# A change to a kernel

A Trainium2 kernel in raw Bass. Each change is traced through the code before it is run; then its result is given, and at the end why.

## The inputs

From the reference program:

~~~python
kernel_name = 'mk_sandwich_d1_jaxref_r8_e04fa8'
_drawn_inputs = setup_inputs
def setup_inputs(seed: int=0):
    np.random.seed(seed)
    _w = jnp.asarray
    def _L0_attn_setup():
        import jax, jax.numpy as jnp
        import numpy as np
        DIM = 256
        HIDDEN = 256
        HEADS = 4
        HD = HIDDEN // HEADS
        EPS = 1e-06
        BATCH = 4
        SEQ = 256
        key = jax.random.key(seed)
        k0, k1, k2, k3 = jax.random.split(key, 4)
        s = 0.02
        x = jax.random.normal(k0, (BATCH, SEQ, DIM), dtype=jnp.float32)
        W_in = jax.random.normal(k1, (HIDDEN, DIM), dtype=jnp.float32) * s
        W_gate = jax.random.normal(k2, (4 * HIDDEN, HIDDEN), dtype=jnp.float32) * s
        b_gate = jnp.zeros((4 * HIDDEN,), dtype=jnp.float32)
        rms_w = jnp.ones((HD,), dtype=jnp.float32)
        W_out = jax.random.normal(k3, (DIM, HIDDEN), dtype=jnp.float32) * s
        return {'x': x, 'W_in': W_in, 'W_gate': W_gate, 'b_gate': b_gate, 'rms_w': rms_w, 'W_out': W_out}
    _L0_attn_in = _L0_attn_setup()
    def _L0_ffn_setup():
        import jax, jax.numpy as jnp
        import numpy as np
        ALPHA = 1.702
        LIMIT = 7.0
        TOP_K = 4
        B, S, H = (1, 128, 256)
        E, D = (16, 256)
        key = jax.random.key(seed)
        ks = jax.random.split(key, 7)
        s = 0.02
        return {'hidden_states': jax.random.normal(ks[0], (B, S, H), dtype=jnp.float32), 'router_weight': jax.random.normal(ks[1], (E, H), dtype=jnp.float32) * s, 'router_bias': jax.random.normal(ks[2], (E,), dtype=jnp.float32) * s, 'gate_up_proj': jax.random.normal(ks[3], (E, H, 2 * D), dtype=jnp.float32) * s, 'gate_up_proj_bias': jax.random.normal(ks[4], (E, 2 * D), dtype=jnp.float32) * s, 'down_proj': jax.random.normal(ks[5], (E, D, H), dtype=jnp.float32) * s, 'down_proj_bias': jax.random.normal(ks[6], (E, H), dtype=jnp.float32) * s}
    _L0_ffn_in = _L0_ffn_setup()
    _d = {'L0_attn_x': _L0_attn_in['x'], 'L0_attn_W_in': _L0_attn_in['W_in'], 'L0_attn_W_gate': _L0_attn_in['W_gate'], 'L0_attn_b_gate': _L0_attn_in['b_gate'], 'L0_attn_rms_w': _L0_attn_in['rms_w'], 'L0_attn_W_out': _L0_attn_in['W_out'], 'L0_ffn_router_weight': _L0_ffn_in['router_weight'], 'L0_ffn_router_bias': _L0_ffn_in['router_bias'], 'L0_ffn_gate_up_proj': _L0_ffn_in['gate_up_proj'], 'L0_ffn_gate_up_proj_bias': _L0_ffn_in['gate_up_proj_bias'], 'L0_ffn_down_proj': _L0_ffn_in['down_proj'], 'L0_ffn_down_proj_bias': _L0_ffn_in['down_proj_bias']}
    _x0 = _d['L0_attn_x']
    _d['L0_attn_x'] = jax.random.normal(jax.random.fold_in(jax.random.key(seed), 1), (16, 256, 256), dtype=_x0.dtype)
    del _x0
    return _d
def setup_inputs(seed=0):
    import zlib
    import numpy as np
    out = dict(_drawn_inputs(seed))
    spreads = {'L0_attn_b_gate': (0.0, 0.1), 'L0_attn_rms_w': (1.0, 0.2)}
    factors = {}
    for name, (base, spread) in spreads.items():
        noise = np.random.default_rng([zlib.crc32(name.encode()), seed]).standard_normal(out[name].shape)
        drawn = base * np.exp(spread * noise) if base else spread * noise
        out[name] = jnp.asarray(drawn.astype(out[name].dtype))
    for name, factor in factors.items():
        out[name] = (out[name] * factor).astype(out[name].dtype)
    return out
~~~

## The kernel

This version passes the check below. Parts that the changes do not touch are left out, as marked.

~~~python
import concourse.bass as bass
from concourse import mybir
from contextlib import ExitStack
import numpy as np
P = 128
BATCH, SEQ, DIM = 16, 256, 256
TOKENS = BATCH * SEQ
HEADS, HD = 4, 64
PAIRS = 2
KT = DIM // P
BLK = 512
BT = BLK // P
NBLK = TOKENS // BLK
NTILE = TOKENS // P
GATES = 4 * DIM
CHUNKS = GATES // P
E, TOPK, FF = 16, 4, 256
ROW = DIM + 2 * E
REGION = TOKENS + P
PAD0 = E * REGION
ZROWS = TOKENS * TOPK
TILES = -(-(ZROWS + E * (P - 1)) // P)
UN = 4
TURNS = -(-TILES // UN)
TILES = TURNS * UN
LIMIT, ALPHA = 7.0, 1.702
LN_EPS, RMS_EPS = 1e-5, 1e-6
MAGIC = float(0x5F3759DF)
PART = 1024
PARTS_GU, PARTS_DN = E * KT * 2 * FF // PART, E * KT * DIM // PART
PARTS = PARTS_GU + PARTS_DN
LATE = 6
EARLY_SPLIT = 6
X_BITS, A_BITS = 11, 9
PER_TURN = 96
C_IDENT, C_HALF, C_IOTA, C_BASE, C_DEST, C_SEL = 0, 128, 130, 146, 162, 178
C_TILE = C_SEL + 8 * P
C_TRI16 = C_TILE + TILES
C_PAD = C_TRI16 + E
C_DUMP = C_PAD + ROW
C_LEN = C_DUMP + UN
B_TRI, B_ONE, B_PICK = 0, 128, 256
B_LEN = B_PICK + E * P
def constants():
    c = np.zeros((P, C_LEN), np.float32)
    p = np.arange(P)
    c[:, C_IDENT:C_IDENT + P] = np.eye(P)
    c[:, C_HALF:C_HALF + 2] = (p[:, None] // HD) == np.arange(2)
    c[:, C_IOTA:C_IOTA + E] = np.arange(E)
    c[:, C_BASE:C_BASE + E] = np.arange(E) * REGION
    c[:, C_DEST:C_DEST + BT * TOPK] = (TOPK * (P * np.arange(BT)[None, :, None] + p[:, None, None])
                                       + np.arange(TOPK)).reshape(P, -1)
    for j in range(BT):
        for q in range(PAIRS):
            for half in range(2):
                lo = C_SEL + (j * PAIRS + q) * P + half * HD
                c[j * HEADS + 2 * q + half, lo:lo + HD] = 1.0
    c[:, C_TILE:C_TILE + TILES] = np.arange(TILES)
    c[:E, C_TRI16:C_TRI16 + E] = np.arange(E)[:, None] <= np.arange(E)
    c[:, C_PAD + DIM:C_PAD + DIM + E] = 2 * ZROWS
    c[:, C_DUMP:C_DUMP + UN] = ZROWS + P * np.arange(UN) + p[:, None]
    b = np.zeros((P, B_LEN), np.float32)
    b[:, B_TRI:B_TRI + P] = p[:, None] < p
    b[:, B_ONE:B_ONE + P] = 1.0
    for e in range(E):
        for part in range(3):
            b[32 * part + e, B_PICK + e * P:B_PICK + (e + 1) * P] = 1.0
    return c, b
class Link:
    def __init__(self, eng, sem):
        self.eng, self.sem, self.n, self.turn = eng, sem, 0, 0
    def __call__(self, ins, apart=False):
        ins.then_inc(self.sem, 1)
        self.n += 1
        self.eng.wait_ge(self.sem, self.n + self.turn)
        if apart:
            self.eng.nop(nofuse=True)
    def send(self, ins):
        ins.then_inc(self.sem, 1)
        self.n += 1
        return self.n + self.turn
    def wait(self, count):
        self.eng.wait_ge(self.sem, count)
    def start(self, i, per):
        self.turn, self.per, self.first = i * per, per, self.n
    def stop(self, turns):
        assert self.n - self.first == self.per, (self.n - self.first, self.per)
        self.n, self.turn = self.first + self.per * turns, 0
def build(nc, x, w_in, w_gate, b_gate, rms_w, w_out, w_router, b_router, w_gu, b_gu, w_dn, b_dn,
# ... lines 90 to 92 left out
    ALU = mybir.AluOpType
    ACT = mybir.ActivationFunctionType
    AX = mybir.AxisListType.X
    ds = bass.ds
    ctx = ExitStack()
    with ctx:
        def sb(name, shape, dt=f32):
            return ctx.enter_context(nc.sbuf_tensor(name, shape, dt))
        def sem(name):
            return ctx.enter_context(nc.semaphore(name))
        routed = nc.dram_tensor("routed", [PAD0 + P, ROW], f32, kind="Internal").ap()
        expert_out = nc.dram_tensor("expert_out", [ZROWS + UN * P, DIM], f32, kind="Internal").ap()
        X = sb("X", [P, NTILE, DIM])
        W = sb("W", [P, (PARTS + 2) * PART])
        K = sb("K", [P, C_LEN])
        KB = sb("KB", [P, B_LEN], bf16)
# ... lines 109 to 111 left out
        Bdn = sb("Bdn", [E, DIM])
        tab_row = sb("tab_row", [1, TILES], i32)
        tab_e = sb("tab_e", [1, TILES], i32)
        tab_pad = sb("tab_pad", [1, E], i32)
        small = sb("small", [P, 1024])
        arena = sb("arena", [P, 12080])
        PS = ctx.enter_context(nc.psum_tensor("PS", [P, 8, 512], f32))
# ... lines 119 to 123 left out
        def cut(n, parts=P):
            lo = at[0]
            at[0] += n
            assert at[0] <= 12080
            return arena[0:parts, lo:lo + n]
# ... lines 129 to 146 left out
        xh, xl, ah, al = [[cut(DIM // 2).bitcast(f16).rearrange("p (k t) -> p k t", k=KT) for _ in range(2)]
                          for _ in range(4)]
        gate = [cut(FF) for _ in range(2)]
        up = [cut(FF) for _ in range(2)]
        sg = [cut(FF) for _ in range(2)]
        glu = [cut(FF) for _ in range(2)]
        act_ = [cut(FF) for _ in range(2)]
# ... lines 154 to 166 left out
        def tiny(n, dt=f32, parts=P):
            lo = sat[0]
            sat[0] += n
            assert sat[0] <= 1024
            v = small[0:parts, lo:lo + n]
            return v if dt == f32 else v.bitcast(dt)
# ... lines 173 to 205 left out
        before = sb("before", [P, E], bf16)
        mstep = sb("mstep", [P, E])
        ended = xT[0:E, 0, 0:TILES]
        rowf = xT[0:1, 1, 0:TILES]
        s_const, s_w, s_moe, s_gate = sem("s_const"), sem("s_w"), sem("s_moe"), sem("s_gate")
        s_late, squared, peak_ready, peak_mm = sem("s_late"), sem("squared"), sem("peak_ready"), sem("peak_mm")
# ... lines 212 to 225 left out
        slot_ready = sem("slot_ready")
        rows_sent = [sem(f"rows_sent{b}") for b in range(2)]
        rows_free = sem("rows_free")
        v_link = sem("v_link")
        cnt_mm, nt_ready, end_mm, cmp_ready = sem("cnt_mm"), sem("nt_ready"), sem("end_mm"), sem("cmp_ready")
        tab_mm, tab_ready, pad_sent = sem("tab_mm"), sem("tab_ready"), sem("pad_sent")
        xg_in = [sem(f"xg_in{u}") for u in range(UN)]
        tr_mm, xh_ready, xl_ready, gu_mm = sem("tr_mm"), sem("xh_ready"), sem("xl_ready"), sem("gu_mm")
        gate_ready, sg_ready, act_ready = sem("gate_ready"), sem("sg_ready"), sem("act_ready")
        aT_mm, ah_ready, al_ready, y2_mm = sem("aT_mm"), sem("ah_ready"), sem("al_ready"), sem("y2_mm")
        y2_ready = sem("y2_ready")
        dst_copied, dst_ready = sem("dst_copied"), sem("dst_ready")
        y_sent = [sem(f"y_sent{u}") for u in range(UN)]
        z_in = [sem(f"z_in{u}") for u in range(4)]
        zs_ready, zs_free = sem("zs_ready"), sem("zs_free")
        zz_ready, zz_free = sem("zz_ready"), sem("zz_free")
        sT_mm, sT_ready = sem("sT_mm"), sem("sT_ready")
        rz_ready, yz_ready, yo_ready = sem("rz_ready"), sem("yz_ready"), sem("yo_ready")
        out_sent, ws_ready = sem("out_sent"), sem("ws_ready")
        block = ctx.enter_context(nc.Block())
        x_v = x.rearrange("(n p) d -> p n d", p=P)
        out_v = out.rearrange("(n p) d -> p n d", p=P)
        def steps(eng, step, link=None, per=0):
            step(0, 0), step(1, 1)
            turns = (NBLK - 3) // 2
            with eng.Fori(0, turns) as i:
                if link:
                    link.start(i, per)
                step(2 * i + 2, 2, i)
                step(2 * i + 3, 3, i)
            if link:
                link.stop(turns)
            for s in range(2 + 2 * turns, NBLK + 2):
                step(s, s)
        def experts(eng, first, n):
            _, values = nc.values_load_multi_w_load_instructions(
                tab_e[0:1, ds(first, n)], engines=[eng], min_val=0, max_val=E - 1,
                skip_runtime_bounds_check_because="the table holds counts, capped at the last expert")
            return values
        def tiles(eng, step, link=None, per=0, name=None):
            def run(first, lo, hi, at, i=None):
                known = experts(name, at, min(hi, TILES) - first) if name else None
                for uj in range(lo, hi):
                    j = uj if i is None else UN * i + uj
                    if name:
                        step(j, uj, i, known[uj - first] if uj - first < len(known) else None,
                             known[uj - 3 - first] if uj - 3 >= first else None)
                    else:
                        step(j, uj, i)
            run(0, 0, UN + 2, 0)
            with eng.Fori(0, TURNS - 2) as i:
                if link:
                    link.start(i, per)
                run(UN - 1, UN + 2, 2 * UN + 2, UN * i + (UN - 1), i)
            if link:
                link.stop(TURNS - 2)
            run(TILES - 5, TILES - 2, TILES + 3, TILES - 5)
        def source(c):
            return W[:, ds((c + 2) * PART, PART)]
        def halves(c, down):
            both = W16[:, ds(c * (2 * PART), 2 * PART)].rearrange("p (e h x) -> p h e x", e=2 if down else 1, h=2)
            return both[:, 0, :, :], both[:, 1, :, :]
        def on(s0, lag):
            return 0 <= s0 - lag < NBLK
        @block.sync
        def _(sp):
            sp.sem_inc(rows_free, 2)
            sp.sem_inc(low_done, 2)
            sp.sem_inc(squared, 1)
            sp.sem_inc(zs_free, 2)
            sp.sem_inc(zz_free, 2)
            sp.sem_inc(y2_ready, 2)
            sp.sem_inc(yz_ready, 2)
            def load_x(b):
                sp.dma_start(X[:, BT * b:BT * (b + 1), :], x_v[:, BT * b:BT * (b + 1), :]).then_inc(s_x[b % 2], 16)
            sp.dma_start(WiT, w_in).then_inc(s_gate, 16)
            sp.dma_start(WgT, w_gate).then_inc(s_gate, 16)
            load_x(0)
            sp.dma_start(K[:, :], cst).then_inc(s_const, 16)
            load_x(1)
            sp.dma_start(KBf, cstb).then_inc(s_const, 16)
            sp.dma_start(WoT, w_out).then_inc(s_w, 16)
            sp.dma_start(WrT, w_router).then_inc(s_w, 16)
            sp.dma_start(bG, b_gate).then_inc(s_w, 16)
            sp.dma_start(rmsw, rms_w).then_inc(s_w, 16)
            sp.dma_start(bR, b_router).then_inc(s_w, 16)
            for b in range(2, NBLK):
                sp.wait_ge(s_x[b % 2], 16 * (b // 2))
                load_x(b)
            sp.dma_start(Bdn[:, :], b_dn).then_inc(s_moe, 16)
            sp.wait_ge(kb_ready, 1)
            def load_weights(lo, hi, done):
                w, first = (w_gu, 0) if lo < PARTS_GU else (w_dn, PARTS_GU)
                sp.dma_start(W[:, (lo + 2) * PART:(hi + 2) * PART],
                             w[:, (lo - first) * PART:(hi - first) * PART]).then_inc(done, 16)
            for c in range(0, PARTS - LATE, 2):
                load_weights(c, c + 2, s_moe)
            sp.wait_ge(bias_zero, 1)
            for part in range(3):
                sp.dma_start(bias_src[32 * part:32 * part + E, :], b_gu).then_inc(bias_in, 16)
            sp.wait_ge(before_ready, NBLK + 1)
            for c in range(PARTS - LATE, PARTS, 2):
                load_weights(c, c + 2, s_late)
            sp.wait_ge(tab_ready, 1)
            pad = K[:, C_PAD:C_PAD + ROW]
            for e in range(E):
                first = sp.value_load(tab_pad[0:1, e:e + 1], min_val=e * REGION, max_val=e * REGION + TOKENS)
                sp.dma_start(routed[ds(first, P), :], pad).then_inc(pad_sent, 16)
            sp.dma_start(routed[PAD0:PAD0 + P, :], pad).then_inc(pad_sent, 16)
            sp.wait_ge(pad_sent, 16 * (E + 1))
            for b in range(2):
                sp.wait_ge(rows_sent[b], 16 * BT * TOPK * NBLK // 2)
            def load_tile(j, u):
                r = sp.value_load(tab_row[0:1, ds(j, 1)], min_val=0, max_val=PAD0)
                sp.dma_start(xg[u], routed[ds(r, P), :]).then_inc(xg_in[u], 16)
# ... lines 341 to 350 left out
            def load_z(n, u):
                sp.dma_start(zin[u], z_v[ds(n, 1), :, :, :].rearrange("n p k d -> (n p) k d")).then_inc(z_in[u], 16)
# ... lines 353 to 360 left out
        def _(pe):
# ... lines 362 to 369 left out
            def transposes_x(t):
                pe.wait_ge(xn_ready, t + 1)
                for k in range(KT):
                    for j in range(BT):
                        last = nc.tensor.transpose(PS[:, k, j * P:(j + 1) * P], xn[:, j, k * P:(k + 1) * P], ident)
                    last.then_inc(xT_mm, 1)
            def gates(t, c, first):
                if c == 0:
                    pe.wait_ge(xT_ready, 2 * t + 2)
                if first or c >= 2:
                    pe.wait_ge(gate_act, 8 * t + (c - 1))
                for k in range(KT):
                    last = mm(PS[:, 2 + c % 2, :], WcT[:, k, c * P:(c + 1) * P], xT[:, k, :],
                              start=(k == 0), stop=(k == KT - 1))
                last.then_inc(gate_mm, 1)
            def mean_square(t):
                pe.wait_ge(csq_ready, t + 1)
                for j in range(BT):
                    for q in range(PAIRS):
                        last = mm(PS[:, 6, HEADS * j + 2 * q:HEADS * j + 2 * q + 2], csq[:, q, j * P:(j + 1) * P],
                                  K[:, C_HALF:C_HALF + 2], start=True, stop=True)
                last.then_inc(ms_mm, 1)
            def rms_transpose(t):
                pe.wait_ge(rms_ready, t + 1)
                nc.tensor.transpose(PS[0:BT * HEADS, 6, P:2 * P], rs[:, BT:BT + BT * HEADS], ident).then_inc(rT_mm, 1)
            def rms_spread(t, later):
                pe.wait_ge(rT_ready, t + 1)
                if later:
                    pe.wait_ge(yn_ready, t)
                for q in range(PAIRS):
                    for j in range(BT):
                        lo = C_SEL + (j * PAIRS + q) * P
                        last = mm(PS[:, 4 + q, j * P:(j + 1) * P], K[0:BT * HEADS, lo:lo + P], rT,
                                  start=True, stop=True)
                last.then_inc(rb_mm, 1)
            def out_product(t):
                pe.wait_ge(h_ready, t + 1)
                for j in range(BT):
                    for q in range(PAIRS):
                        last = mm(PS[:, 4 + j // 2, (j % 2) * DIM:(j % 2 + 1) * DIM], hT[:, q, j * P:(j + 1) * P],
                                  WoT[:, q, :], start=(q == 0), stop=(q == PAIRS - 1))
                last.then_inc(y_mm, 1)
            def transposes_x2(t, rw):
                pe.wait_ge(x2_ready, t + 1)
                for k in range(KT):
                    for j in range(BT):
                        last = nc.tensor.transpose(PS[:, k, j * P:(j + 1) * P], rw[:, j, k * P:(k + 1) * P], ident)
                    last.then_inc(x2T_mm, 1)
            def logits(t):
                pe.wait_ge(x2T_ready, 2 * t + 2)
                for j in range(BT):
                    for k in range(KT):
                        last = mm(PS[:, 7, E * j:E * (j + 1)], x2T[:, k, j * P:(j + 1) * P], WrT[:, k, :],
                                  start=(k == 0), stop=(k == KT - 1))
                last.then_inc(log_mm, 1)
            def ranks(t):
                pe.wait_ge(chosen_ready, t + 1)
                pe.wait_ge(before_ready, t + 1)
                R = PS[:, 7, 256:256 + BT * E].rearrange("p (j e) -> p j e", e=E)
# ... lines 429 to 435 left out
            def peaks(which):
                pe.wait_ge(peak_ready, which + 1)
                nc.tensor.transpose(PS[:, 6, which * P:(which + 1) * P], spread[which], ident).then_inc(peak_mm, 1)
            def step(s, s0, i=None):
# ... lines 440 to 442 left out
                for c in range(CHUNKS):
                    if new:
                        gates(s, c, s0 > 0)
                    if c == 2 and mid:
                        mean_square(s - 1)
                    if c == 3 and mid:
                        rms_transpose(s - 1)
                    if c == 4 and mid:
                        rms_spread(s - 1, s0 > 1)
                    if c == 4 and old:
                        transposes_x2(s - 2, rows[s0 % 2])
                    if c == 5 and old:
                        logits(s - 2)
                    if c == 5 and mid:
                        out_product(s - 1)
                    if c == 6 and old:
                        ranks(s - 2)
                if on(s0, -1):
# ... lines 461 to 463 left out
            pe.wait_ge(wc_copy, 4)
            transposes_x(0)
            pe.wait_ge(kb_ready, 1)
            steps(pe, step)
            pe.wait_ge(before_ready, NBLK + 1)
            mm(PS[0:1, 0, 0:E], KB[:, B_ONE:B_ONE + 1], before[:, :], start=True, stop=True)
            mm(PS[0:E, 1, 0:1], before[:, :], KB[:, B_ONE:B_ONE + 1], start=True, stop=True).then_inc(cnt_mm, 1)
            pe.wait_ge(nt_ready, 1)
            mm(PS[0:E, 2, 0:1], K[0:E, C_TRI16:C_TRI16 + E], nt_col, start=True, stop=True).then_inc(end_mm, 1)
            pe.wait_ge(cmp_ready, 1)
            mm(PS[0:1, 3, 0:TILES], K[0:E, C_TRI16 + E - 1:C_TRI16 + E], ended, start=True, stop=True)
            mm(PS[0:1, 4, 0:TILES], dl_col, ended, start=True, stop=True).then_inc(tab_mm, 1)
            pe.wait_ge(tab_ready, 1)
            peaks(1)
            pe.wait_ge(bias_done, 1)
            pe.wait_ge(low_done, PARTS + 2)
            def tile_transposes(j, uj, i):
                pe.wait_ge(xg_in[uj % UN], 16 * (uj // UN + 1) if i is None else 16 * i + 16 * (uj // UN + 1))
                for k in range(KT):
                    last = nc.tensor.transpose(PS[:, uj % 2, k * P:(k + 1) * P],
                                               xg[uj % UN][:, k * P:(k + 1) * P], ident)
                last.then_inc(tr_mm, 1)
            def gate_up(j, uj, e):
                acc = PS[:, 2 + uj % 2, :]
                mm(acc, KB[:, ds(e * P + B_PICK, P)], bias_gu[:, :], start=True, stop=False)
                pe.wait_ge(xh_ready, j + 1)
                pe.wait_ge(xl_ready, j + 1)
                w = W16[:, ds(e * (2 * PART), 2 * PART)]
                for k in range(KT):
                    hi, lo = [w[:, h * PART + k * 2 * FF:h * PART + (k + 1) * 2 * FF] for h in range(2)]
                    mm(acc, xh[uj % 2][:, k, :], hi, start=False, stop=False)
                    mm(acc, xh[uj % 2][:, k, :], lo, start=False, stop=False)
                    last = mm(acc, xl[uj % 2][:, k, :], hi, start=False, stop=(k == KT - 1))
                last.then_inc(gu_mm, 1)
            def act_transposes(j, uj):
                pe.wait_ge(act_ready, j + 1)
                for k in range(KT):
                    last = nc.tensor.transpose(PS[:, 4 + uj % 2, k * P:(k + 1) * P],
                                               act_[uj % 2][:, k * P:(k + 1) * P], ident)
                last.then_inc(aT_mm, 1)
            def down(j, uj, e):
                pe.wait_ge(y2_ready, j + 1)
                pe.wait_ge(ah_ready, j + 1)
                pe.wait_ge(al_ready, j + 1)
                acc = PS[:, 6 + uj % 2, 0:DIM]
                w = W16[:, ds(e * PART + PARTS_GU * 2 * PART, PART)]
                for k in range(KT):
                    hi, lo = [w[:, h * PART // 2 + k * DIM:h * PART // 2 + (k + 1) * DIM] for h in range(2)]
                    mm(acc, ah[uj % 2][:, k, :], hi, start=(k == 0), stop=False)
                    mm(acc, ah[uj % 2][:, k, :], lo, start=False, stop=False)
                    last = mm(acc, al[uj % 2][:, k, :], hi, start=False, stop=(k == KT - 1))
                last.then_inc(y2_mm, 1)
            def tile_step(j, uj, i, new, old):
                running = i is not None
                if uj == 0:
                    tile_transposes(0, 0, None)
                if uj >= 2 and (running or j - 2 < TILES):
                    act_transposes(j - 2, uj - 2)
                if running or j + 1 < TILES:
                    tile_transposes(j + 1, uj + 1, i)
                if uj >= 3:
                    down(j - 3, uj - 3, old)
                if running or j < TILES:
                    gate_up(j, uj, new)
            tiles(pe, tile_step, name=mybir.EngineType.PE)
            def transpose_weights(g, b):
                pe.wait_ge(ws_ready, g + 1)
                for u in range(BT):
                    last = nc.tensor.transpose(PS[0:E, b, u * P:(u + 1) * P], ws[b][:, u, :], ident)
                last.then_inc(sT_mm, 1)
            def combine(g, b, more=True):
                pe.wait_ge(sT_ready, g + 1)
                pe.wait_ge(yz_ready, g + 1)
                for h in range(2):
                    for u in range(2):
                        mm(PS[:, 2 + 2 * b + h, u * DIM:(u + 1) * DIM], sT[b][:, (2 * h + u) * P:(2 * h + u + 1) * P],
                           Bdn[:, :], start=(u == 0), stop=False)
                if more:
                    transpose_weights(g + 1, 1 - b)
                for h in range(2):
                    pe.wait_ge(zz_ready, 2 * g + (h + 1))
                    mm(PS[:, 2 + 2 * b + h, :], ident, zz[h], start=False, stop=True).then_inc(zz_free, 1)
            transpose_weights(0, 0)
            with pe.Fori(0, NBLK // 2 - 1) as i:
                for b in range(2):
                    combine(2 * i + b, b)
            combine(NBLK - 2, 0)
            combine(NBLK - 1, 1, False)
        @block.scalar
        def _(act):
            def copy(o, i, **kw):
                return nc.scalar.activation(o, i, ACT.Copy, **kw)
            for n in range(2):
                for m in range(KT):
                    act.wait_ge(wc_mm, 2 * n + m + 1)
                    copy(WcT[:, m, n * 512:(n + 1) * 512], PS[:, 2 * n + m, :]).then_inc(wc_copy, 1)
            def evac_x(t):
                for k in range(KT):
                    act.wait_ge(xT_mm, 2 * t + (k + 1))
                    copy(xT[:, k, :], PS[:, k, :]).then_inc(xT_ready, 1)
            def gate_chunk(t, c, s0):
                kind, q = c // 2, c % 2
                if c == 0 and s0 >= 1:
                    act.wait_ge(cell_ready, t)
                if c == 6 and s0 >= 2:
                    act.wait_ge(h_ready, t - 1)
                act.wait_ge(gate_mm, 8 * t + (c + 1))
                nc.scalar.activation((g_c, g_i, g_f, g_o[s0 % 2])[kind][:, q, :], PS[:, 2 + c % 2, :],
                                     ACT.Exp if kind == 1 else ACT.Tanh, bias=bG[:, c:c + 1],
                                     scale=1.0 if kind < 2 else 0.5).then_inc(gate_act, 1)
                if c == 5:
                    act.wait_ge(gate_act, 8 * t + 6)
                    copy(g_f, g_f, bias=0.5, scale=0.5).then_inc(f_ready, 1)
            def norm_x(t):
                for j in range(BT):
                    n = ds(BT * t + j, 1)
                    last = nc.scalar.activation(xn[:, j, :], X[:, n, :].rearrange("p n d -> p (n d)"), ACT.Identity,
                                                bias=mr1[:, n], scale=r1[:, n])
                last.then_inc(xn_ready, 1)
            def norm_x1(t, par):
                act.wait_ge(r3_ready, t + 1)
                act.wait_ge(rows_free, t + 1)
                for j in range(BT):
                    last = nc.scalar.activation(rows[par][:, j, 0:DIM],
                                                X[:, ds(BT * t + j, 1), :].rearrange("p n d -> p (n d)"),
                                                ACT.Identity, bias=mr3[:, j:j + 1], scale=rs[:, j:j + 1])
                last.then_inc(x2_ready, 1)
            def square(t, par, later):
                act.wait_ge(cell_ready, t + 1)
                if later:
                    act.wait_ge(ms_mm, t)
                nc.scalar.activation(csq, cell[par], ACT.Square).then_inc(csq_ready, 1)
            def rms_row(t):
                act.wait_ge(rT_mm, t + 1)
                copy(rT, PS[0:BT * HEADS, 6, P:2 * P]).then_inc(rT_ready, 1)
            def tanh_c(t):
                act.wait_ge(cn_ready, t + 1)
                nc.scalar.activation(cn, cn, ACT.Tanh, scale=rmsw).then_inc(tanh_ready, 1)
            def norm_y(t):
                act.wait_ge(r2_ready, t + 1)
                for j in range(BT):
                    last = nc.scalar.activation(yn[:, j, :], PS[:, 4 + j // 2, (j % 2) * DIM:(j % 2 + 1) * DIM],
                                                ACT.Identity, bias=mr2[:, j:j + 1], scale=r2[:, j:j + 1])
                last.then_inc(yn_ready, 1)
            def evac_x2(t):
                for k in range(KT):
                    act.wait_ge(x2T_mm, 2 * t + (k + 1))
                    copy(x2T[:, k, :], PS[:, k, :]).then_inc(x2T_ready, 1)
            def weights_exp(t):
                act.wait_ge(wdiff, t + 1)
                nc.scalar.activation(wexp, wexp, ACT.Exp).then_inc(wexp_ready, 1)
            def squares(c):
                act.wait_ge(squared, c + 1)
                nc.scalar.activation(junk, source(c), ACT.Square, accum_out=ssq[:, ds(c, 1)]).then_inc(squared, 1)
            def high(c, down):
                act.wait_ge(low_done, c + 1)
                hi, lo = halves(c, down)
                nc.scalar.activation(hi, source(c).rearrange("p (e x) -> p e x", e=2 if down else 1), ACT.Copy,
                                     scale=w_scale[down]).then_inc(high_done, 1)
            def step(s, s0, i=None):
                new, mid, old = on(s0, 0), on(s0, 1), on(s0, 2)
                if s0 == NBLK + 1:
                    act.wait_ge(scale_ready, 1)
                    for c in range(EARLY_SPLIT):
                        high(c, 0)
                for c in range(CHUNKS):
                    if c == 1 and mid:
                        square(s - 1, (s0 - 1) % 2, s0 > 1)
                    if new:
                        gate_chunk(s, c, s0)
                    if i is not None and c in (0, 2, 6, 7):
                        if s0 == 2 and c == 0:
                            act.wait_ge(s_moe, 16 * (1 + (PARTS - LATE) // 2))
                        squares(4 * s + ((0, 2, 6, 7).index(c) - 8))
                    if c == 3 and mid:
                        rms_row(s - 1)
                    if c == 3 and old:
                        norm_x1(s - 2, s0 % 2)
                    if c == 4 and mid:
                        tanh_c(s - 1)
                    if c == 4 and old:
                        evac_x2(s - 2)
                    if c == 5 and on(s0, -1):
                        if s0 == 0:
                            act.wait_ge(r1_ready, 2)
                        norm_x(s + 1)
                    if c == 5 and old:
                        weights_exp(s - 2)
                if on(s0, -1):
                    evac_x(s + 1)
                if mid:
                    norm_y(s - 1)
                if s0 == 6:
                    for c in range(PARTS_GU, PARTS - LATE):
                        squares(c)
            act.wait_ge(r1_ready, 1)
            norm_x(0)
            evac_x(0)
            act.wait_ge(half_b, 1)
            steps(act, step)
            with act.Fori(EARLY_SPLIT, PARTS_GU) as i:
                high(i, 0)
            act.wait_ge(s_late, 16 * LATE // 2)
            for c in range(PARTS - LATE, PARTS):
                squares(c)
            act.wait_ge(scale_ready, 2)
            with act.Fori(PARTS_GU, PARTS) as i:
                high(i, 1)
            def evac_tile(j, uj):
                act.wait_ge(tr_mm, j + 1)
                copy(xh[uj % 2], PS[:, uj % 2, 0:DIM].rearrange("p (k t) -> p k t", k=KT),
                     scale=float(2 ** X_BITS)).then_inc(xh_ready, 1)
            def tile_step(j, uj, i=None):
                running = i is not None
                if uj == 0:
                    evac_tile(0, 0)
                if uj >= 2 and (running or j - 2 < TILES):
                    act.wait_ge(aT_mm, j - 1)
                    copy(ah[uj % 2], PS[:, 4 + uj % 2, 0:FF].rearrange("p (k t) -> p k t", k=KT),
                         scale=act_scale).then_inc(ah_ready, 1)
                if running or j + 1 < TILES:
                    evac_tile(j + 1, uj + 1)
                if uj >= 3:
                    u = (uj - 3) % UN
                    act.wait_ge(dst_ready, j - 2)
                    if uj - 3 >= UN:
                        turn = (uj - 3) // UN
                        act.wait_ge(y_sent[u], 16 * i + 16 * turn if running else 16 * turn)
                    act.wait_ge(y2_mm, j - 2)
                    copy(yb[u], PS[:, 6 + (uj + 1) % 2, 0:DIM], scale=wgt[u]).then_inc(y2_ready, 1)
                if running or j < TILES:
                    act.wait_ge(gate_ready, j + 1)
                    nc.scalar.activation(sg[uj % 2], gate[uj % 2], ACT.Tanh, scale=ALPHA / 2).then_inc(sg_ready, 1)
            tiles(act, tile_step)
            for u in range(UN):
                act.wait_ge(y_sent[u], 16 * TURNS)
            def store(g):
                act.wait_ge(yo_ready, g + 1)
                act.dma_start(out_v[:, ds(BT * g, BT), :], X[:, ds(BT * g, BT), :]).then_inc(out_sent, 16)
            def stage_weights(g, b):
                copy(ws[b], Wd[:, ds(BT * g, BT), :]).then_inc(ws_ready, 1)
            def evac_weights(g, b):
                act.wait_ge(sT_mm, g + 1)
                copy(sT[b], PS[0:E, b, :]).then_inc(sT_ready, 1)
            def group(g, b, first=False, ahead=2):
                if ahead > 0:
                    evac_weights(g + 1, 1 - b)
                if ahead > 1:
                    stage_weights(g + 2, b)
                act.wait_ge(rz_ready, g + 1)
                for u in range(BT):
                    last = nc.scalar.activation(yz[b][:, u, :], PS[:, 2 + 2 * b + u // 2, (u % 2) * DIM:(u % 2 + 1) * DIM],
                                                ACT.Identity, bias=mr2[:, u:u + 1], scale=r2[:, u:u + 1])
                last.then_inc(yz_ready, 1)
                if not first:
                    store(g - 1)
            stage_weights(0, 0)
            stage_weights(1, 1)
            evac_weights(0, 0)
            group(0, 0, True)
            group(1, 1)
            with act.Fori(1, NBLK // 2 - 1) as i:
                group(2 * i, 0)
                group(2 * i + 1, 1)
            group(NBLK - 2, 0, ahead=1)
            group(NBLK - 1, 1, ahead=0)
            store(NBLK - 1)
        @block.gpsimd
        def _(pool):
            def wait(s, n):
                pool.wait_ge(s, n)
                if not isinstance(n, int):
                    pool.nop(nofuse=True)
            def step(s, s0, i=None):
                if on(s0, 2):
                    wait(slot_ready, s - 1)
                    for jk in range(BT * TOPK):
                        idx = slot[s0 % 2][:, jk:jk + 1].bitcast(u32)
                        pool.indirect_dma_start(routed, bass.IndirectOffsetOnAxis(ap=idx, axis=0),
                                                rows[s0 % 2][:, jk // TOPK, :], None).then_inc(rows_sent[s0 % 2], 16)
                    n = 16 * BT * TOPK
                    pool.wait_ge(rows_sent[s0 % 2], n * (s0 // 2) if i is None else n * i + n * (s0 // 2))
                    pool.sem_inc(rows_free, 1)
            steps(pool, step)
            pool.wait_ge(tab_ready, 1)
            def tile_step(j, uj, i, e, _):
                running = i is not None
                if uj >= 2 and (running or j - 2 < TILES):
                    u = (uj - 2) % UN
                    wait(y2_ready, j + 1)
                    pool.indirect_dma_start(expert_out, bass.IndirectOffsetOnAxis(ap=dst[u], axis=0),
                                            yb[u], None).then_inc(y_sent[u], 16)
                if running or j < TILES:
                    u = uj % UN
                    turn = uj // UN
                    if turn:
                        wait(y_sent[u], 16 * i + 16 * turn if running else 16 * turn)
                    wait(xg_in[u], 16 * i + (16 + 16 * turn) if running else 16 + 16 * turn)
                    pool.tensor_copy(wraw[u], xg[u][:, ds(e + (DIM + E), 1)])
                    pool.tensor_copy(dstf[u], xg[u][:, ds(e + DIM, 1)]).then_inc(dst_copied, 1)
# ... lines 764 to 769 left out
            def pair_sums(n, u, i):
                wait(z_in[u], 16 * i + 16)
                if u % 2 == 0:
                    wait(zs_free, 2 * i + (u // 2 + 1))
                pool.tensor_tensor(zs[u // 2][:, u % 2], zin[u][:, 0:2, :], zin[u][:, 2:4, :], ALU.add).then_inc(zs_ready, 1)
# ... lines 775 to 778 left out
        def _(dve):
            v = nc.vector
            L = Link(dve, v_link)
            def newton(w, o, last=None):
                a, b, y, s = na[:, 0:w], nb_[:, 0:w], ny[:, 0:w], nv[:, 0:w]
                L(v.tensor_scalar(a.bitcast(i32), s.bitcast(i32), 1, None, ALU.logical_shift_right))
                L(v.tensor_scalar(y.bitcast(i32), a.bitcast(i32), -1.0, MAGIC, ALU.mult, ALU.add))
                for n in range(3):
                    L(v.tensor_tensor(a, y, y, ALU.mult))
                    L(v.scalar_tensor_tensor(b, a, -0.5, s, ALU.mult, ALU.mult))
                    (last if last and n == 2 else L)(
                        v.scalar_tensor_tensor(y if n < 2 else o, b, 1.5, y, ALU.add, ALU.mult))
            v.memset(bias_src[:, :], 0.0).then_inc(bias_zero, 1)
            v.memset(before[:, :], 0.0).then_inc(before_ready, 1)
            def stats_x(place):
                for j in range(BT):
                    last = v.bn_stats(st2[:, j, :], X[:, ds(place + j, 1), :].rearrange("p n d -> p (n d)"))
                L(last, True)
                for j in range(BT):
                    last = v.bn_aggr(mv2[:, j, :], st2[:, j, :])
                L(last)
                L(v.tensor_copy(mv1[:, ds(place, BT), :], mv2))
            def norms_x(lo, hi):
                L(v.tensor_scalar(nv[:, 0:hi - lo], mv1[:, lo:hi, 1], LN_EPS, None, ALU.add))
                newton(hi - lo, r1[:, lo:hi])
                v.scalar_tensor_tensor(mr1[:, lo:hi], mv1[:, lo:hi, 0], -1.0, r1[:, lo:hi], ALU.mult,
                                       ALU.mult).then_inc(r1_ready, 1)
# ... lines 806 to 823 left out
            def scan(t, par):
                dve.wait_ge(gate_act, 8 * t + 4)
                L(v.tensor_tensor(g_i, g_i, g_c, ALU.mult))
                dve.wait_ge(f_ready, t + 1)
                for q in range(PAIRS):
                    for b in range(BLK // SEQ):
                        w = slice(b * SEQ, (b + 1) * SEQ)
                        last = v.tensor_tensor_scan(cell[par][:, q, w], g_f[:, q, w], g_i[:, q, w], 0.0,
                                                    ALU.mult, ALU.add)
                last.then_inc(cell_ready, 1)
            def stats(src, mv, eps):
                dve.nop(nofuse=True)
                for j in range(BT):
                    last = v.bn_stats(st2[:, j, :], src(j))
                L(last, True)
                for j in range(BT):
                    last = v.bn_aggr(mv[:, j, :], st2[:, j, :])
                L(last)
                L(v.tensor_scalar(nv[:, 0:BT], mv[:, :, 1], eps, None, ALU.add))
            def residual(t):
                Xb = X[:, ds(BT * t, BT), :]
                dve.wait_ge(yn_ready, t + 1)
                L(v.tensor_tensor(Xb, Xb, yn, ALU.add))
                stats(lambda j: X[:, ds(BT * t + j, 1), :].rearrange("p n d -> p (n d)"), mv3, LN_EPS)
# ... lines 848 to 854 left out
                    def done(ins):
                        ins.then_inc(rms_ready, 1)
                        dve.wait_ge(rms_ready, t + 1)
# ... lines 858 to 862 left out
            def y_stats(t):
                dve.wait_ge(y_mm, t + 1)
                stats(lambda j: PS[:, 4 + j // 2, (j % 2) * DIM:(j % 2 + 1) * DIM], mv2, 4 * LN_EPS)
# ... lines 866 to 884 left out
            def scale_cell(t, par):
                dve.wait_ge(rb_mm, t + 1)
                v.tensor_tensor(cn, cell[par], PS[:, 4:6, :], ALU.mult).then_inc(cn_ready, 1)
            def hidden(t, par):
                dve.wait_ge(tanh_ready, t + 1)
                v.scalar_tensor_tensor(hT, g_o[par], 1.0, cn, ALU.add, ALU.mult).then_inc(h_ready, 1)
            JK = [P, BT, TOPK, E]
# ... lines 892 to 910 left out
                def product(src):
                    return L.send(v.tensor_tensor(prod[:, :, :, :], oh[:, :, :, :], src.unsqueeze(3).to_broadcast(JK),
                                                  ALU.mult))
                def total(o):
                    return L.send(v.tensor_reduce(o, prod[:, :, :, :].rearrange("p j k e -> p j e k"), AX, ALU.add))
# ... lines 916 to 948 left out
            def alternate(one, other):
                chains = [one, other]
                while chains:
                    for chain in list(chains):
                        if next(chain, "end") == "end":
                            chains.remove(chain)
# ... lines 955 to 964 left out
                def power(o, sign, exponent):
                    return v.tensor_scalar(o.bitcast(i32), expo, sign * 2.0 ** 23, exponent * 2.0 ** 23, ALU.mult, ALU.add)
# ... lines 967 to 977 left out
            def low(c, down):
                dve.wait_ge(high_done, c + 1)
                dve.nop(nofuse=True)
                hi, lo = halves(c, down)
                v.scalar_tensor_tensor(lo, source(c).rearrange("p (e x) -> p e x", e=2 if down else 1), w_scale[down],
                                       hi, ALU.mult, ALU.subtract).then_inc(low_done, 1)
            def step(s, s0, i=None):
# ... lines 985 to 990 left out
                if old:
                    residual(s - 2)
                if mid or old:
                    block_norms(s - 1, mid, old)
                if s0 == NBLK + 1:
# ... lines 996 to 999 left out
                    hidden(s - 1, pm)
                if old:
                    choose(s - 2, po)
                if mid:
                    y_stats(s - 1)
                alternate(y_norm() if mid else iter(()), row_tails(s - 2, po) if old else iter(()))
                if old:
                    slots(s - 2, po)
            steps(dve, step, L, PER_TURN)
            dve.wait_ge(cnt_mm, 1)
            L(v.tensor_tensor(tab_pad[:, :], PS[0:1, 0, 0:E], K[0:1, C_BASE:C_BASE + E], ALU.add))
            L(v.tensor_scalar(cnt_i, PS[0:E, 1, 0:1], float(P - 1), None, ALU.add))
            L(v.tensor_scalar(cnt_i, cnt_i, 7, None, ALU.logical_shift_right))
            L(v.tensor_copy(nt_col, cnt_i))
            v.tensor_scalar(dl_col, nt_col, -float(P), float(REGION), ALU.mult, ALU.add).then_inc(nt_ready, 1)
            dve.wait_ge(end_mm, 1)
            L(v.tensor_copy(end_col, PS[0:E, 2, 0:1]))
            v.tensor_scalar(ended, K[0:E, C_TILE:C_TILE + TILES], end_col, None, ALU.is_ge).then_inc(cmp_ready, 1)
            dve.wait_ge(tab_mm, 1)
            L(v.scalar_tensor_tensor(rowf, K[0:1, C_TILE:C_TILE + TILES], float(P), PS[0:1, 4, 0:TILES],
                                     ALU.mult, ALU.add))
            L(v.tensor_scalar(tab_row[:, :], rowf, float(PAD0), None, ALU.min))
            v.tensor_scalar(tab_e[:, :], PS[0:1, 3, 0:TILES], float(E - 1), None, ALU.min).then_inc(tab_ready, 1)
            with dve.Fori(EARLY_SPLIT, PARTS_GU) as i:
                low(i, 0)
            rest = cell[0][:, 0, :]
            mid_part = cell[0][:, 1, 0:FF].bitcast(bf16)
            dve.wait_ge(bias_in, 48)
            L(v.tensor_scalar(bias_src[:, :], bias_src[:, :], gu_one, None, ALU.mult))
            L(v.tensor_copy(bias_gu[:, :], bias_src[:, :]))
            L(v.tensor_tensor(rest, bias_src[:, :], bias_gu[:, :], ALU.subtract))
            L(v.tensor_copy(bias_gu[32:64, :], rest[32:64, :]))
            L(v.tensor_copy(mid_part, rest))
            L(v.tensor_tensor(rest, rest, mid_part, ALU.subtract))
            v.tensor_copy(bias_gu[64:96, :], rest[64:96, :]).then_inc(bias_done, 1)
            scales(1)
            with dve.Fori(PARTS_GU, PARTS) as i:
                low(i, 1)
            def x_low(j, uj):
                dve.wait_ge(xh_ready, j + 1)
                v.scalar_tensor_tensor(xl[uj % 2], PS[:, uj % 2, 0:DIM].rearrange("p (k t) -> p k t", k=KT),
                                       float(2 ** X_BITS), xh[uj % 2], ALU.mult, ALU.subtract).then_inc(xl_ready, 1)
            def a_low(j, uj):
                dve.wait_ge(ah_ready, j + 1)
                v.scalar_tensor_tensor(al[uj % 2], PS[:, 4 + uj % 2, 0:FF].rearrange("p (k t) -> p k t", k=KT),
                                       act_scale, ah[uj % 2], ALU.mult, ALU.subtract).then_inc(al_ready, 1)
            def tile_step(j, uj, i=None):
                running = i is not None
                b = uj % 2
                if uj == 0:
                    x_low(0, 0)
                    x_low(1, 1)
                if running or j < TILES:
                    dve.wait_ge(gu_mm, j + 1)
                    v.tensor_scalar(gate[b], PS[:, 2 + b, 0:FF], gu_inv, LIMIT, ALU.mult, ALU.min).then_inc(gate_ready, 1)
                    L.send(v.tensor_scalar(up[b], PS[:, 2 + b, FF:2 * FF], gu_hi, gu_lo, ALU.min, ALU.max))
                if uj >= 1 and (running or j - 1 < TILES):
                    a_low(j - 1, uj - 1)
                if running or j + 2 < TILES:
                    x_low(j + 2, uj + 2)
                if running or j < TILES:
                    dve.wait_ge(sg_ready, j + 1)
                    L(v.scalar_tensor_tensor(glu[b], sg[b], 1.0, gate[b], ALU.add, ALU.mult))
                    v.scalar_tensor_tensor(act_[b], up[b], gu_one, glu[b], ALU.add, ALU.mult).then_inc(act_ready, 1)
            tiles(dve, tile_step, L, 2 * UN)
            def sum_pairs(g, h):
                dve.wait_ge(zs_ready, BT * g + (2 * h + 2))
                dve.nop(nofuse=True)
                dve.wait_ge(zz_free, 2 * g + (h + 1))
                n = L.send(v.tensor_tensor(zz[h], zs[h][:, :, 0, :], zs[h][:, :, 1, :], ALU.add))
                L.wait(n)
                dve.sem_inc(zs_free, 1)
                dve.sem_inc(zz_ready, 1)
            def add_z(g, b):
                Xb = X[:, ds(BT * g, BT), :]
                dve.wait_ge(yz_ready, g + 3)
                v.tensor_tensor(Xb, Xb, yz[b], ALU.add).then_inc(yo_ready, 1)
            def group(g, b, first=False, last=False):
                def rest():
                    if not last:
                        for h in range(2):
                            sum_pairs(g + 1, h)
                            yield
                    if not first:
                        add_z(g - 1, 1 - b)
                dve.wait_ge(zz_free, 2 * g + 4)
                stats(lambda j: PS[:, 2 + 2 * b + j // 2, (j % 2) * DIM:(j % 2 + 1) * DIM], mv2, LN_EPS)
                alternate(y_norm(rz_ready), rest())
            for h in range(2):
                sum_pairs(0, h)
            group(0, 0, first=True)
            with dve.Fori(0, NBLK // 2 - 1) as i:
                L.start(i, 32)
                group(2 * i + 1, 1)
                group(2 * i + 2, 0)
            L.stop(NBLK // 2 - 1)
            group(NBLK - 1, 1, last=True)
            add_z(NBLK - 1, 1)
def kernel(**inputs):
    import concourse.bacc as bacc
    from concourse.bass_utils import run_bass_kernel_spmd
    a = {n: np.asarray(inputs[n]) for n in inputs}
    def tiles_of(w):
        return np.ascontiguousarray(w.reshape(-1, P, w.shape[-1]).transpose(1, 0, 2))
    order = (3, 0, 1, 2)
    wg = a["L0_attn_W_gate"].reshape(PAIRS, 2, 4, HD, DIM)[:, :, order].transpose(2, 0, 1, 3, 4).reshape(GATES, DIM)
    bg = a["L0_attn_b_gate"].reshape(PAIRS, 2, 4, HD)[:, :, order].transpose(2, 0, 1, 3).reshape(CHUNKS, P)
    gu = a["L0_ffn_gate_up_proj"].reshape(E, KT, P, FF, 2).transpose(2, 0, 1, 4, 3)
    dn = a["L0_ffn_down_proj"].reshape(E, KT, P, DIM).transpose(2, 0, 1, 3)
    cst, cstb = constants()
    arrays = {
        "x": np.ascontiguousarray(a["L0_attn_x"].reshape(TOKENS, DIM)),
        "w_in": tiles_of(a["L0_attn_W_in"]),
        "w_gate": tiles_of(wg.T),
        "b_gate": np.ascontiguousarray(bg.T),
        "rms_w": np.ascontiguousarray(np.tile(a["L0_attn_rms_w"], 2).reshape(P, 1)),
        "w_out": tiles_of(a["L0_attn_W_out"].T),
        "w_router": tiles_of(a["L0_ffn_router_weight"].T),
        "b_router": np.ascontiguousarray(np.broadcast_to(a["L0_ffn_router_bias"], (P, E))),
        "w_gu": np.ascontiguousarray(gu).reshape(P, -1),
        "b_gu": np.ascontiguousarray(a["L0_ffn_gate_up_proj_bias"].reshape(E, FF, 2).transpose(0, 2, 1)).reshape(E, 2 * FF),
# ... lines 1121 to 1127 left out
    args = [nc.dram_tensor(n, v.shape, f32, kind="ExternalInput").ap() for n, v in arrays.items()]
    out = nc.dram_tensor("out", [TOKENS, DIM], f32, kind="ExternalOutput").ap()
# ... lines 1130 to 1133 left out
~~~

## The check

Each version is built for the chip and then run in the instruction-level simulator with its race detector on. The run must end, and the outputs must be finite and agree with the reference within bounds. A version can fail by a data race, a semaphore race, a deadlock, NaN or inf, wrong values, a read of memory that it has not written, or a refusal by the build. The simulator fills memory that was never written with NaN and refuses most reads of bytes that still belong to an earlier tile.

## Change 1, to the kernel above

~~~diff
--- before.py
+++ after.py
@@ -20,7 +20,7 @@
 PAD0 = E * REGION
 ZROWS = TOKENS * TOPK
 TILES = -(-(ZROWS + E * (P - 1)) // P)
-UN = 4
+UN = 6
 TURNS = -(-TILES // UN)
 TILES = TURNS * UN
 LIMIT, ALPHA = 7.0, 1.702
~~~

### Trace

1. The diff has one hunk: `UN = 4` becomes `UN = 6`. It reaches `TURNS`, `TILES`, `C_DUMP`/`C_LEN`, the rows of `expert_out`, the `xg_in` and `y_sent` semaphore lists, and the slot indices `uj % UN` of `xg`, `yb`, `wraw`, `dstf`, `dst` and `wgt`. It also reaches the loop bounds in `tiles` and the DVE link's `per` of `2 * UN`.

2. Constants. ZROWS = 4096 * 4 = 16384, and E * (P - 1) = 2032. The sum 18416 over 128 rounds up to 144. TURNS was 36 and becomes 24, so TILES stays 144. `C_LEN` grows by two words and the dump columns get six entries. `expert_out` has ZROWS + 6 * 128 rows, and the largest dump row is ZROWS + 640 + 127, so the rows fit.

3. Space. Two more `xg` (288 words each) and, if the slots are cut from the arena, two more `yb` (256 words) add 1088 words. The arena cuts are partly left out, so the total against 12080 cannot be formed. The same holds for `small` against 1024. This stays an open, modest risk of a refused build.

4. Does slot parity survive? PSUM banks and the double buffers use `uj % 2`, with `j = UN * i + uj`. UN = 6 is even, so `uj % 2` equals `j % 2`. In the loop PE alternates banks 2 and 3, as the readers do. This closes.

5. Expert registers in the loop: `run(UN - 1, UN + 2, 2 * UN + 2, UN * i + (UN - 1), i)`. It loads 14 - 5 = 9 values starting at tile 6i + 5. At uj = 8, j = 6i + 8 uses `known[3]`, tile 6i + 8, and the old one is `known[0]`, tile 6i + 5. At uj = 13 they are `known[8]` and `known[5]`. The indices are right; nine live values rather than seven also need registers, a budget the Trainium skill does not say.

6. Link count: each DVE tile step makes one `L.send` (up) and one `L` (glu). Six steps give 12, equal to `per` = 2 * 6. The assertion in `stop` holds.

7. Is `yb[u]` still protected at uj = 8, where uj - 3 = 5 is below UN and ACT skips its `y_sent` wait? In steady state tile 6i + 5 was prepared by Pool at uj = 11 of the previous trip. Its turn is 1, so it waited for `y_sent[5]` at 16(i - 1) + 16 = 16i. ACT waits `dst_ready`, which follows that preparation, though its increment is in left-out lines. No printed line contradicts the order.

8. Coverage of steps. The prologue `run(0, 0, UN + 2, 0)` does steps 0 to 7. The loop has TURNS - 2 = 22 trips over uj = 8 to 13:
   - i = 0 gives j = 8 to 13.
   - i = 10 gives 68 to 73.
   - i = 21 gives 134 to 139.

   The tail is `run(TILES - 5, TILES - 2, TILES + 3, TILES - 5)`, with steps 142 to 146. What does 140 and 141? With UN = 4 the last trip was i = 33, uj = 9, j = 141, and the tail joined at 142. The loop ends at TILES - UN + 1, so the literal TILES - 2 fits only UN = 4. Steps 140 and 141 are emitted by no engine that uses `tiles`.

9. Does that hang or merely drop rows? PE after step 139 has run `gate_up` for 0 to 139, so `gu_mm` is 140. `act_transposes` ran up to 137, so `aT_mm` is 138. DVE after step 139 has `act_ready` at most 140. At step 142 PE first meets `act_transposes(140, 140)`, whose `pe.wait_ge(act_ready, j + 1)` asks for 141. DVE at step 142 first meets `dve.wait_ge(gu_mm, j + 1)`, asking for 143 against 140. ACT meets `act.wait_ge(aT_mm, j - 1)`, asking for 141 against 138.

10. Can any other engine release them? `act_ready` is incremented only in DVE's tile step, `gu_mm` only in `gate_up`, and `aT_mm` only in `act_transposes`. All are behind those waits. Pool at step 142 waits `y2_ready` for 143. The initial 2 plus tiles 0 to 136 give 139, so it stops too. No schedule satisfies the set.

11. Sync's tile loop is partly left out. Whatever it loads raises `xg_in` only, which does not feed the three blocked waits.

12. Ranking: the cyclic wait at the join between loop and tail is certain on every schedule once the build succeeds. The only earlier candidates are an unseen space, register or layout limit from steps 3 and 5, for which no printed line gives a failure. The forecast is a deadlock near the end of the expert phase, with PE, DVE and ACT stopped at step 142.

Verdict before the run: it deadlocks (chance of passing: 2 in 100).

### Result

The version deadlocked.

~~~text
DeadlockException: Deadlock detected!
simulate(): machine quiescent with 16 timeline(s) still parked — deadlock:
  Core 0: ACT waits for PE, PE waits for DVE, DVE waits for ACT.
  The program has branches, so an instruction said to be still to come may never run.
  Core 0: ACT is stuck at I-3724 (Activation, kernel.py:555): aT_mm (Sem175) is 138 and must be >= 141. PE I-2375 (Matmult, kernel.py:501) would add 1, but comes 1 instruction after I-2374, where PE is stuck; 3 more instructions would add to it.
  Core 0: PE is stuck at I-2374 (Matmult, kernel.py:501): act_ready (Sem174) is 139 and must be >= 141. DVE I-6358 (TensorScalarPtr, kernel.py:1063) adds 1 on each pass of its loop, and DVE is st
~~~

## Trying a fix

Steps 8 and 9 name the skipped steps 140 and 141. They fit aT_mm 138 against 141 and PE's wait for act_ready 141. The value 139 places DVE in step 139, at `a_low` of tile 138; the message's DVE part is cut. The tail must start at TILES - UN + 2.

~~~diff
--- before.py
+++ after.py
@@ -280,5 +280,5 @@
             if link:
                 link.stop(TURNS - 2)
-            run(TILES - 5, TILES - 2, TILES + 3, TILES - 5)
+            run(TILES - UN - 1, TILES - UN + 2, TILES + 3, TILES - UN - 1)
         def source(c):
             return W[:, ds((c + 2) * PART, PART)]
~~~

The loop ends at step 139 and the tail now runs 140 to 146, so each tile passes every stage once. The tail loads seven expert values from tile 137, fewer than the nine of the loop, and `known[0]` is the old expert of step 140. Slots and turns follow from `uj`. The risk left is Sync's left-out tile loop and the phase behind the deadlock; a pass is likely. Chance of passing: 82 in 100.

The patched version passed the check.

The pass confirms that the tail joins the loop at step 140 and that Sync's left-out tile loop and the later phase hold with six slots, in the simulator; the patched version was not run on a chip. The patch cures the fault: it adds no wait, keeps `UN = 6` whole and gives up no overlap. With `UN = 4` it yields the old bounds.

## Why change 1 failed

The rule comes from the code: a wait can end only if a step that is emitted, and not itself blocked behind the same waits, supplies the increments. Before the change the loop ended at step 141, so the literal start of 142 in the tail joined it without a gap. A chip would hang as well (not run); the hang page of the Trainium skill names unsatisfiable semaphore waits as a usual cause.

The trace in hindsight. The forecast of a deadlock was right, and step 8 decided it. Step 9 is false in "DVE at step 142 first meets `dve.wait_ge(gu_mm, j + 1)`": DVE stops at step 139 in `a_low`, which needs `ah_ready` at 139 against 138; ACT would have raised it in the skipped step 140. So "All are behind those waits" in step 10 is false for `act_ready`: DVE's next increment of it stands behind this wait in `a_low`, which step 9 does not name. Step 10 is false in "Pool at step 142 waits `y2_ready` for 143": Pool already stops at step 139, needing 140 against 139. Step 12 is false in "PE, DVE and ACT stopped at step 142", as to DVE. Step 9's figures for PE's wait and for ACT match the message. The run reaching the simulator settles the space and register doubts of steps 3 and 5. Step 7 leaned on the left-out `dst_ready` increment; the patched version passed with that order unchanged.

To carry over. When an unroll factor changes in a software-pipelined loop, compute the last step of the loop and the first step of the tail, and look for literals that fit only the old factor. Then find each engine's first blocked wait, starting inside the last loop step.
